# A change to a kernel

A Trainium2 kernel in raw Bass. Each change is traced through the code before it is run; then its result is given, and at the end why.

## The inputs

From the reference program:

~~~python
kernel_name = 'mk_xattn_seq_d1_seqx_r8_48d724'
~~~

The reference program's inputs, by name, type and shape:

~~~text
x: float32 [8, 256, 128]
ctx_768: float32 [8, 1601, 96]
L0_xattn_wq1: float32 [128, 1024]
L0_xattn_wk1: float32 [128, 1024]
L0_xattn_wv1: float32 [128, 1024]
L0_xattn_wo1: float32 [1024, 128]
L0_xattn_bo1: float32 [128]
L0_xattn_g1: float32 [128]
L0_xattn_b1: float32 [128]
L0_xattn_wq2: float32 [128, 1024]
L0_xattn_wk2: float32 [96, 1024]
L0_xattn_wv2: float32 [96, 1024]
L0_xattn_wo2: float32 [1024, 128]
L0_xattn_bo2: float32 [128]
L0_xattn_g2: float32 [128]
L0_xattn_b2: float32 [128]
L0_xattn_w_ff1: float32 [128, 1024]
L0_xattn_b_ff1: float32 [1024]
L0_xattn_w_ff2: float32 [512, 128]
L0_xattn_b_ff2: float32 [128]
L0_xattn_g3: float32 [128]
L0_xattn_b3: float32 [128]
~~~

## The kernel

This version passes the check below. Parts that the changes do not touch are left out, as marked.

~~~python
from contextlib import ExitStack
import concourse.bass as bass
from concourse import mybir
F32 = mybir.dt.float32
F32R = mybir.dt.float32r
ACT = mybir.ActivationFunctionType
ALU = mybir.AluOpType
AX = mybir.AxisListType
P = 128
AUG = 96
EPS = 1e-5
PAIR = 2
NSB = 3
NPS = 4
WARM_UP = 13
LEAD_PE = 3
LEAD_ACT = 2
# ... lines 18 to 27 left out
        self.W = PAIR * self.SQ
# ... lines 29 to 32 left out
        self.CT = -(-self.SK // P)
# ... lines 34 to 36 left out
def count(value):
    return max(value, 0) if isinstance(value, int) else value
class Stage:
    def __init__(self, name, nt, krows, last_rows, drows, qrows, ahead, nq, mx_groups):
        self.name = name
        self.nt = nt
        self.krows = krows
        self.lrows = [P] * (nt - 1) + [last_rows]
# ... lines 45 to 47 left out
        self.nq = nq
        self.mx_groups = mx_groups
    def bank(self, g, t):
        return (g * self.nt + t) % NSB
    def slot(self, hp, t):
        return (hp * self.nt + t) % NPS
class Pair:
    def __init__(self, b, bs, hp, np_):
        self.b, self.bs, self.hp, self.np_ = b, bs, hp, np_
        self.g = b * np_ + hp
    def next(self, n, last_b):
        if self.hp + n < self.np_:
            return Pair(self.b, self.bs, self.hp + n, self.np_)
        if last_b:
            return None
        return Pair(self.b + 1, self.bs + 1, self.hp + n - self.np_, self.np_)
def build(nc, x, ctx, w, out):
    sh = Shapes(x, ctx, w["wq1"], w["w_ff1"])
    B, SQ, D, H, NP_, QT, W, CT, DC = sh.B, sh.SQ, sh.D, sh.H, sh.NP, sh.QT, sh.W, sh.CT, sh.DC
    NSLAB, HC, FC, HD = sh.NSLAB, sh.HC, sh.FC, sh.HD
    SCALE = float(sh.DH) ** -0.5
    SKP = CT * P
# ... lines 70 to 73 left out
    SELF = Stage("self", QT, [P] * QT, P, P, P, 4, 4, 2)
    CROSS = Stage("cross", CT, [P] * CT, sh.CLAST, DC + 1, DC, 2, 4, 16)
    STAGES = (SELF, CROSS)
    with ExitStack() as stack:
# ... lines 78 to 80 left out
        def sem(name):
            return stack.enter_context(nc.semaphore(name))
# ... lines 83 to 89 left out
        zeros = sb("zeros", [P, CT, 1])
# ... lines 91 to 107 left out
        zn_hi = sb("zn_hi", [P, 2, QT, P], F32R)
        zn_lo = sb("zn_lo", [P, 2, QT, P], F32R)
        craw = sb("craw", [P, CT, DC])
        ct_hi = sb("ct_hi", [DC + 1, 2, SKP], F32R)
# ... lines 112 to 115 left out
        cn_hi = sb("cn_hi", [P, 2, CT, DC + 2], F32R)
        cn_lo = sb("cn_lo", [P, 2, CT, DC + 2], F32R)
        cn_end = sb("cn_end", [P, 2, DC + 2], F32R)
        q_hi = sb("q_hi", [P, 4, W], F32R)
        q_lo = sb("q_lo", [P, 4, W], F32R)
        p_32 = sb("p_32", [P, NPS, W])
        p_hi = sb("p_hi", [P, NPS, W], F32R)
        p_lo = sb("p_lo", [P, NPS, W], F32R)
        mxp = sb("mxp", [P, 4, 4, 4])
        negm = sb("negm", [P, 4, 4], F32R)
        u_sb = sb("u_sb", [P, 2, W])
# ... lines 127 to 132 left out
        w2 = sb("w2", [P, FC, D])
        def flat(t):
            return t.rearrange("p a c -> p (a c)")[:, 0:SKP]
        x_old = a_both.rearrange("p a h c -> p a (h c)")[:, :, 0:SKP]
        x_stat = [x_old[:, 0], x_old[:, 1], x_new[:, 0], x_new[:, 1]]
# ... lines 138 to 143 stand in the diff
        banks = [stack.enter_context(nc.psum_tensor(f"bank{i}", [P, 512], F32)) for i in range(8)]
        s_ps = banks[0:3]
        u_ps = banks[3]
        mx_ps = banks[4:6]
        o_ps = banks[6]
# ... lines 149 to 156 left out
        gb_in = [sem(f"gb{i}_in") for i in (1, 2, 3)]
        x_in, x0_in, bias_in, consts, ctx_in, stored = (
            sem(n) for n in ("x_in", "x0_in", "bias_in", "consts", "ctx_in", "stored"))
        w_in = [sem(f"w{c}_in") for c in "qkv"]
        w_rest = [sem(f"w{c}_rest_in") for c in "qk"]
        wo_in, ff_in, mt_made, mt_step, bias_added = (
            sem(n) for n in ("wo_in", "ff_in", "mt_made", "mt_step", "bias_added"))
        w_ready, w_act, w_dve, a_ready, a_hi_done, a_lo_done, bm_set, ones_set = (
            sem(n) for n in ("w_ready", "w_act", "w_dve", "a_ready", "a_hi_done", "a_lo_done", "bm_set", "ones_set"))
        wt2_ready, wt2_dve, a2_ready, a2_hi_done, a2_lo_done, b_made, b_copied = (
            sem(n) for n in ("wt2_ready", "wt2_dve", "a2_ready", "a2_hi_done", "a2_lo_done", "b_made", "b_copied"))
        wr_ready, wr_done, wk_done, diff_done, d_ready, dhi_done, dlo_done, kap_ready, kap_done, qr_ready, qr_done = (
# ... lines 169 to 174 stand in the diff
        wff_ready, wff_hi, wff_lo = sem("wff_ready"), sem("wff_hi"), sem("wff_lo")
        LN = ("var_ready", "rstd_made", "stat_step", "row_step", "z_made", "zt_ready")
        S = {}
        for st in STAGES:
            S[st.name] = {n: sem(f"{st.name}_{n}") for n in (
                "scores_ready", "exp_done", "plo_done", "pv_done", "q_ready", "qhi_done", "qlo_done",
# ... lines 181 to 183 left out
        for st in STAGES:
            S[st.name]["mrow_in"] = [sem(f"{st.name}_mrow_in{k}") for k in range(st.nq)]
        FFN = {n: sem(f"ff_{n}") for n in LN}
        ff1_ready, gelu_done, act_done, ff2_ready, ff_added = (
            sem(n) for n in ("ff1_ready", "gelu_done", "act_done", "ff2_ready", "ff_added"))
        ffz_hi, ffz_lo = sem("ffz_hi"), sem("ffz_lo")
        PREP = 3
        FFN_POWER = (2, 3, 6)
        FFN_NORM = {(0, 6): ("sums", 0, (0, 1)), (0, 9): ("sums", 0, (2, 3)), (1, 6): ("var", 0, ()),
                    (1, 8): ("sums", 1, (0, 1)), (1, 10): ("sums", 1, (2, 3)), (2, 6): ("var", 1, ()),
                    (3, 4): ("rows", 0, (0,)), (3, 6): ("rows", 0, (1,)), (3, 8): ("rows", 0, (2,)),
                    (3, 10): ("rows", 0, (3,)), (4, 4): ("rows", 1, (0,)), (4, 6): ("rows", 1, (1,)),
                    (4, 8): ("rows", 1, (2,)), (4, 10): ("rows", 1, (3,)), (5, 4): ("sums", 2, (0, 1)),
                    (5, 6): ("sums", 2, (2, 3)), (5, 8): ("var", 2, ()), (7, 9): ("rows", 2, (0, 1)),
                    (7, 11): ("rows", 2, (2, 3))}
# ... lines 199 to 204 left out
        def tile_ahead(st, pr, t, n, last):
            nxt = pr.next((t + n) // st.nt, last)
            return (nxt, (t + n) % st.nt) if nxt else None
        def first_tiles(st, n):
            return [(Pair(0, 0, i // st.nt, NP_), i % st.nt) for i in range(n)]
# ... lines 210 to 214 left out
        B_ORDER = (0, 2, 1, 3)
# ... lines 216 to 226 left out
        def caught_up(hp, t):
            n = sum(sum(c) for c in CATCH_UP[:hp]) + sum(CATCH_UP[hp][:t])
            out = []
            for i in range(n, n + CATCH_UP[hp][t]):
                pr = C0.next(1 + i // 16, False)
                out.append(("mx", (pr, range(i % 16, i % 16 + 1))))
            return out
        def start(st):
            if st is CROSS:
                return [("q", (C0.next(1, False), prep_ps))]
# ... lines 237 to 240 left out
        def plan(st, pr, last):
            steps = [[] for _ in range(st.nt)]
            nxt = pr.next(st.ahead, last)
            prep = needs_prep(st, pr, last)
            first = isinstance(pr.b, int) and pr.b == 0
            if st is SELF:
                before = pr.next(st.ahead - 1, last)
# ... lines 248 to 251 left out
                if first and pr.hp == 0:
                    steps[0] += [("b", 0), ("b", 1)]
                    steps[1].append(("wt1", 5))
                if first and pr.hp == 1:
# ... lines 256 to 263 left out
                if last:
# ... lines 265 to 268 left out
                    for t in range(st.nt):
# ... lines 270 to 285 left out
            if first:
                for k in range(CT):
                    if (pr.hp, k) in CROSS_FIRST:
                        steps[k].append(CROSS_FIRST[pr.hp, k])
            after = pr.next(1, last)
            if after:
                for k in range(4):
                    steps[(1 if pr.g == 0 else 4 if pr.g < 3 or pr.hp == NP_ - 1 else 5) + k].append(("kap", (after, k)))
            if pr.g == 0:
                steps[5].append(("qr", (after, m_ps)))
# ... lines 296 to 311 left out
        CGROUPS = [range(0, 4), range(4, 8), range(8, CT_A), range(CT_A, CT)]
        DGROUPS = [range(0, 3), range(3, 7), range(7, CT_A), range(CT_A, CT)]
        DIFFS = ((CT_A, CT), (10, CT_A), (7, 10), (4, 7), (3, 4))
# ... lines 315 to 323 left out
        def m_row(pr):
            return slice(pr.hp % 2 * W, pr.hp % 2 * W + W)
# ... lines 326 to 331 left out
        SPLITS = [range(0, 3)] + [range(n, n + 2) for n in range(3, CT, 2)]
# ... lines 333 to 336 left out
        WT_PS = (s_ps[0], s_ps[1], s_ps[2], s_ps[0], u_ps, o_ps)
        A_PS = (m_ps, mx_ps[0], o_ps, mx_ps[1])
        def bank_view(bank, c, rows=P):
            return bank[0:rows, 0:4 * c].rearrange("p (h c) -> p h c", h=4)
# ... lines 341 to 349 left out
        gate_ps = [s_ps[0], mx_ps[0]]
        lin_ps = [s_ps[1], mx_ps[1]]
        ff2_ps = [s_ps[2], u_ps]
# ... lines 353 to 358 left out
        def load_context(sp, b):
            full = (CT - 1) * P
            one = isinstance(b, int)
            src = ctx[b] if one else ctx[bass.ds(b, 1)].rearrange("o s d -> (o s) d")
            sp.dma_start(craw[:, 0:CT - 1, :], src[0:full, :].rearrange("(t p) d -> p t d", p=P)).then_inc(ctx_in, 16)
            sp.dma_start(craw[0:sh.CLAST, CT - 1, :], src[full:sh.SK, :]).then_inc(ctx_in, 16)
            sp.dma_start(craw[sh.CLAST:P, CT - 1, :], src[full:full + TWICE, :]).then_inc(ctx_in, 16)
        def load_end(sp, b, kp):
            sp.wait_ge(S["cross"]["vlo_done"], (b + 1) * len(SPLITS))
            high, low, end = (t.bitcast(F32) for t in (cn_hi[:, kp, CT - 1, :], cn_lo[:, kp, CT - 1, :], cn_end[:, kp, :]))
# ... lines 369 to 371 left out
        def mrows(sp, st):
            s = S[st.name]
            def row(pr):
                if st is SELF:
                    sp.wait_ge(s["mx_read"], mx_count(st, pr) + st.mx_groups)
# ... lines 377 to 382 stand in the diff
                    if st is SELF:
                        dst = q_hi[AUG:AUG + 1, q, j * P:(j + 1) * P]
                    else:
                        dst = ct_hi[AUG:AUG + 1, pr.bs % 2, m_row(pr)][:, j * P:(j + 1) * P]
                    sp.dma_start(dst.bitcast(F32), negm[:, q, j:j + 1].bitcast(F32)).then_inc(s["mrow_in"][q], 16)
            def kap_rows(pr, n, parts=range(4)):
                sp.wait_ge(kap_done, 4 * pr.g + 2 * n + 2)
                if pr.g > 0:
                    sp.wait_ge(s["scores_ready"], (pr.g - 1) * CT + (7, CT)[n])
# ... lines 392 to 397 stand in the diff
                    sp.wait_ge(s["scores_ready"], (b * NP_ - 1) * CT + DGROUPS[n][-1] + 1)
                src = dk_hi[0:DC, dcols(n)].bitcast(F32).rearrange("p (o c) -> p o c", o=1).to_broadcast([DC, 2, dwidth(n)])
                for dst in parts:
                    sp.dma_start(dst[0:DC, :, dcols(n)].bitcast(F32), src).then_inc(d_in[n], 16)
            def body(pr, last):
# ... lines 403 to 406 left out
                        sp.wait_ge(d_ready, 4)
                    load_context(sp, pr.b + 1)
                if st is CROSS:
                    after = pr.next(1, last)
# ... lines 411 to 416 stand in the diff
                        d_rows(pr.b + 1, 1)
                    if after:
                        kap_rows(after, 0)
                    if after and pr.g == 0:
                        row(after)
                    if new:
                        d_rows(pr.b + 1, 2)
                    k = st.slot(pr.hp, CT - 1)
                    sp.wait_ge(s["exp_done"], (pr.g + 1) * CT)
                    sp.dma_start(p_lo[sh.CLAST:sh.CLAST + LEFT, k, :].bitcast(F32),
                                 p_hi[TWICE:sh.CLAST, k, :].bitcast(F32)).then_inc(s["prow_in"], 16)
                    if new:
                        d_rows(pr.b + 1, 3)
                    if after:
                        kap_rows(after, 1)
                    return
                nxt = pr.next(st.ahead, last)
# ... lines 434 to 448 left out
            for pr in ahead_pairs(st) if st is SELF else (C0,):
# ... lines 450 to 454 left out
                if st is SELF and pr.hp == 2:
                    for i, n in enumerate(("bo1", "bo2", "b_ff2")):
                        sp.dma_start(bo[:, i, :], w[n].rearrange("(o d) -> o d", o=1).to_broadcast([P, D])).then_inc(bias_in, 16)
# ... lines 458 to 489 left out
        def split_context(pool, b, kp, n):
            s, tiles = S["cross"], slice(SPLITS[n][0], SPLITS[n][-1] + 1)
# ... lines 492 to 494 left out
            nc.gpsimd.tensor_tensor(out=cn_hi[:, kp, tiles, 0:DC], in0=craw[:, tiles, :],
                                    in1=zeros[:, tiles, 0:1].to_broadcast([P, len(SPLITS[n]), DC]),
                                    op=ALU.add).then_inc(s["vhi_done"], 1)
            pool.wait_ge(s["vhi_done"], k + 1)
            nc.gpsimd.tensor_tensor(out=cn_lo[:, kp, tiles, 0:DC], in0=craw[:, tiles, :],
                                    in1=cn_hi[:, kp, tiles, 0:DC].bitcast(F32), op=ALU.subtract).then_inc(s["vlo_done"], 1)
        def difference_context(pool):
            pool.wait_ge(S["cross"]["ctx_ready"], 4)
            pool.wait_ge(S["cross"]["vlo_done"], len(SPLITS))
            for n, (t0, t1) in enumerate(((10, CT), (7, 10), (4, 7), (3, 4))):
                if n:
                    pool.wait_ge(diff_done, n)
                nc.gpsimd.tensor_tensor(out=craw[:, t0:t1, :], in0=craw[:, t0:t1, :], in1=craw[:, t0 - 3:t1 - 3, :],
                                        op=ALU.subtract).then_inc(diff_done, 1)
        def difference_transposed(pool, b):
            pool.wait_ge(c32_done, 4 * b)
            for n, (t0, t1) in enumerate(DIFFS):
                if n:
                    pool.wait_ge(c32_diff, len(DIFFS) * (b - 1) + n)
                nc.gpsimd.tensor_tensor(out=ct32_tiles(t0, t1), in0=ct32_tiles(t0, t1), in1=ct32_tiles(t0 - 3, t1 - 3),
                                        op=ALU.subtract).then_inc(c32_diff, 1)
        def high_difference(pool, b, n):
            pool.wait_ge(c32_diff, len(DIFFS) * b)
            t0, t1 = DGROUPS[n][0], DGROUPS[n][-1] + 1
            high, src = (t.rearrange("p (t c) -> p t c", c=P) for t in (dk_hi[0:DC, dcols(n)], ct32_tiles(t0, t1)))
            nc.gpsimd.tensor_tensor(out=high, in0=src, in1=zeros[0:DC, t0:t1, 0:1].to_broadcast([DC, t1 - t0, P]),
                                    op=ALU.add).then_inc(dhi_done, 1)
        def low_difference(pool, b, n):
            pool.wait_ge(dhi_done, 4 * b + n + 1)
            pool.wait_ge(kap_ready, 4 * (b * NP_ - 1) + n + 1)
            nc.gpsimd.tensor_tensor(out=dk_lo[0:DC, dcols(n)], in0=ct32_tiles(DGROUPS[n][0], DGROUPS[n][-1] + 1),
                                    in1=dk_hi[0:DC, dcols(n)].bitcast(F32), op=ALU.subtract).then_inc(dlo_done, 1)
        @block.gpsimd
        def _(pool):
            g = nc.gpsimd
            def power(s, c, k, n):
# ... lines 531 to 536 stand in the diff
                    if st is SELF and 4 <= pr.g < 4 + len(SPLITS):
                        split_context(pool, 0, 0, pr.g - 4)
                    if st is SELF and pr.g == 4 + len(SPLITS) + 4:
                        difference_context(pool)
                    if st is CROSS and not last and 1 <= pr.hp <= 5:
                        pool.wait_ge(s["pv_done"], pr.b * (NP_ * CT))
                        for n in (pr.hp - 1,) if pr.hp < 5 else (4, 5):
                            split_context(pool, pr.b + 1, (pr.bs + 1) % 2, n)
                        if pr.hp == PREP + 1:
                            difference_transposed(pool, pr.b + 1)
                        if pr.hp == 5:
                            for n in range(4):
                                high_difference(pool, pr.b + 1, n)
# ... lines 550 to 555 stand in the diff
                        power(S["cross"], 0, 0, QT)
                    if last and st is CROSS and pr.hp in FFN_POWER:
                        c = FFN_POWER.index(pr.hp)
                        power(FFN, c, c % 2, 4)
                    pool.wait_ge(s["out_read"], pr.g + 1)
                    if pr.hp == 0:
                        if not (isinstance(pr.b, int) and pr.b == 0):
# ... lines 563 to 565 left out
                        n = STAGES.index(st)
                        before = bo[:, n:n + 1, :].to_broadcast([P, QT, D])
# ... lines 568 to 579 left out
            g.affine_select(out=fold[:], in_=ident[:], compare_op=ALU.not_equal, fill=-1.0, base=-AUG,
# ... lines 581 to 585 left out
            g.memset(bm[AUG:AUG + 1, :, D:D + 1], 1.0).then_inc(bm_set, 1)
# ... lines 587 to 589 left out
            g.memset(ones0[AUG:AUG + 1].bitcast(F32), 1.0).then_inc(ones_set, 1)
# ... lines 591 to 598 left out
            g.memset(bm[AUG:AUG + 1, :, 0:D], 0.0).then_inc(bm_set, 1)
            pool.wait_ge(bm_set, 3)
            add_pairs(CROSS)
            for c in range(4):
# ... lines 603 to 606 left out
                g.tensor_tensor(out=v, in0=v, in1=bo[:, 2:3, :].to_broadcast([P, 4, D]),
                                op=ALU.add).then_inc(bias_added, 1)
        @block.scalar
        def _(act):
            def copy(dst, src):
                return nc.scalar.activation(dst, src, ACT.Copy)
            def context_group(n, b, kp, bank):
                s = S["cross"]
                act.wait_ge(s["ctx_ready"], b * 4 + n + 1)
                cols = slice(CGROUPS[n][0] * P, CGROUPS[n][0] * P + width(n))
                copy(ct_hi[0:DC, kp, cols], bank[0:DC, 0:width(n)]).then_inc(s["chi_done"], 1)
            def wt_copy(i):
                if by_act(i):
                    m, k = i // 2, i % 2
                    act.wait_ge(w_ready, W_ORDER.index(i) + 1)
                    copy(wt[:, m, 4 * k:4 * k + 4, :], bank_view(WT_PS[i], P)).then_inc(w_act, 1)
            def a_high(i):
                act.wait_ge(a_ready, i + 1)
                copy(a_heads(a_hi, i, P), bank_view(A_PS[i], P)).then_inc(a_hi_done, 1)
            def d_high(n, b, bank):
                if b == 0 and n == 0:
# ... lines 628 to 633 stand in the diff
            def query_rest(pr, bank):
                act.wait_ge(qr_ready, pr.g + 1)
                for hh in range(PAIR):
                    i = copy(q_lo[DC:P, pr.hp % CROSS.nq, hh * SQ:hh * SQ + SQ], bank[QROWS * hh:QROWS * hh + QROWS, 0:SQ])
                i.then_inc(qr_done, 1)
            def b_copy(n):
                if n >= 4:
                    act.wait_ge(b_made, n + 1)
                    act.wait_ge(bm_set, 3)
                    copy(b_heads(n), bank_view(b_bank(n), D, DC)).then_inc(b_copied, 1)
            def scale_out(s, g):
                act.wait_ge(s["rden_made"], g + 1)
                act.wait_ge(s["pair_added"], count(g))
# ... lines 647 to 651 left out
            def z_parts(st, b, kp, bank):
                s = S[st.name]
                act.wait_ge(s["zt_ready"], b + 1)
                i = copy(zt_hi[:, kp, :], bank[:, 0:SQ])
                if st is SELF:
                    i = copy(zn_hi[:, kp, :, :], z[:, kp, 0:QT, :])
                i.then_inc(s["zhi_done"], 1)
            def queries(st, pr, bank):
                s = S[st.name]
                act.wait_ge(s["q_ready"], pr.g + 1)
                copy(q_hi[:, pr.hp % st.nq, :], bank[:]).then_inc(s["qhi_done"], 1)
            def attention(st):
                s = S[st.name]
                def u_copy(g, k):
                    act.wait_ge(s["pv_done"], (g + 1) * st.nt)
                    act.wait_ge(s["out_ready"], count(g - 1))
                    copy(u_sb[0:st.drows, k, :], u_ps[0:st.drows, :]).then_inc(s["u_copied"], 1)
                def exponentials(pr, t):
                    r, bank, k, kr = pr.g * st.nt + t, st.bank(pr.g, t), st.slot(pr.hp, t), st.krows[t]
                    act.wait_ge(s["scores_ready"], r + 1)
                    act.wait_ge(s["pv_done"], count(r - NPS + 1))
                    nc.scalar.activation(p_32[0:kr, k, :], s_ps[bank][0:kr, :], ACT.Exp, scale=SCALE)
                    nc.scalar.activation(p_hi[0:kr, k, :], s_ps[bank][0:kr, :], ACT.Exp,
                                         scale=SCALE).then_inc(s["exp_done"], 1)
                def body(pr, last):
                    steps, nxt = plan(st, pr, last)
                    for t in range(st.nt):
                        if t == 0 and not (isinstance(pr.g, int) and pr.g == 0):
                            u_copy(pr.g - 1, (pr.hp - 1) % 2)
# ... lines 681 to 686 stand in the diff
                            if what == "prep":
                                context_group(arg, pr.b + 1, (pr.bs + 1) % 2, o_ps)
                            if what == "q":
                                queries(st, *arg)
# ... lines 691 to 708 left out
                            if what == "scale" and not (isinstance(pr.g, int) and pr.g < arg):
# ... lines 710 to 717 left out
                for pr, t in first_tiles(st, LEAD_ACT):
# ... lines 719 to 738 left out
            def high(c):
                act.wait_ge(FFN["zt_ready"], c + 1)
                copy(q_hi[:, c, :], t_ps[c][:]).then_inc(ffz_hi, 1)
            act.wait_ge(bias_in, 64)
            for c in range(4):
                if c >= 2:
                    high(c)
                for f in range(FC):
                    if (c, f) == (0, 2):
                        scale_out(S["cross"], B * NP_ - 1)
                    act.wait_ge(ff1_ready, 8 * c + 2 * f + 1)
                    act.wait_ge(act_done, count(FC * c + f - 1))
                    nc.scalar.activation(p_32[:, f % 2, :], gate_ps[f % 2][:], ACT.Gelu,
                                         bias=bff1[:, FC + f:FC + f + 1]).then_inc(gelu_done, 1)
        @block.vector
        def _(dve):
            v = nc.vector
            def d_low(n, b, bank):
# ... lines 757 to 762 stand in the diff
            def wr_copy(i):
                dve.wait_ge(wr_ready, i + 1)
                src = prep_ps[:].rearrange("p (h c) -> p h c", h=8)
                v.tensor_copy(a2_hi[:, 8 * i:8 * i + 8, DC:P], src[:, :, 0:QROWS])
                v.tensor_copy(wq_r[:, 8 * i:8 * i + 8, :], src[:, :, QROWS:sh.DH]).then_inc(wr_done, 1)
# ... lines 768 to 770 left out
            def wt_copy(i):
                if not by_act(i):
                    m, k = i // 2, i % 2
                    dve.wait_ge(w_ready, W_ORDER.index(i) + 1)
                    v.tensor_copy(wt[:, m, 4 * k:4 * k + 4, :], bank_view(WT_PS[i], P)).then_inc(w_dve, 1)
            def a_low(i):
                dve.wait_ge(a_hi_done, i + 1)
                v.tensor_tensor(out=a_heads(a_lo, i, P), in0=bank_view(A_PS[i], P),
                                in1=a_heads(a_hi, i, P).bitcast(F32), op=ALU.subtract).then_inc(a_lo_done, 1)
# ... lines 780 to 784 left out
            def a2_parts(i):
                k = A_ORDER[i]
                high, src = heads(a2_hi, k % 2, k // 2, DC), bank_view(prep_ps, DC)
                dve.wait_ge(a2_ready, i + 1)
                v.tensor_copy(high, src).then_inc(a2_hi_done, 1)
                dve.wait_ge(a2_hi_done, i + 1)
                v.tensor_tensor(out=heads(a2_lo, k % 2, k // 2, DC), in0=src, in1=high.bitcast(F32),
                                op=ALU.subtract).then_inc(a2_lo_done, 1)
# ... lines 793 to 797 left out
            def make_mt(parts):
# ... lines 799 to 802 left out
                for k, i in parts:
                    dve.wait_ge(mt_step, k + 1)
                    col = mt[:, k, AUG:AUG + 1]
# ... lines 806 to 826 left out
            def ln_rows(s, tiles, c, k, part=None):
# ... lines 828 to 831 left out
                for i in part:
                    v.tensor_scalar(z[:, k, i, :], tiles[i], mv[:, k, i, 0:1], rstd[:, k, i:i + 1],
                                    ALU.subtract, ALU.mult).then_inc(s["row_step"], 1)
                if part[-1] == n - 1:
                    dve.wait_ge(s["row_step"], c * n + n)
                    v.memset(z[:, k, 0:n, AUG:AUG + 1], 1.0).then_inc(s["z_made"], 1)
            def z_parts(st, b, kp, bank):
                s = S[st.name]
                dve.wait_ge(s["zhi_done"], b + 1)
                i = v.tensor_tensor(out=zt_lo[:, kp, :], in0=bank[:, 0:SQ],
                                    in1=zt_hi[:, kp, :].bitcast(F32), op=ALU.subtract)
                if st is SELF:
                    i = v.tensor_tensor(out=zn_lo[:, kp, :, :], in0=z[:, kp, 0:QT, :],
                                        in1=zn_hi[:, kp, :, :].bitcast(F32), op=ALU.subtract)
# ... lines 846 to 853 left out
            def add_batch(st, b):
                s = S[st.name]
                dve.wait_ge(s["pair_added"], (b + 1) * NP_)
                rows = xs[:, bass.ds(b * QT, QT), :]
                v.tensor_tensor(out=rows, in0=o_sum[:], in1=rows, op=ALU.add).then_inc(s["batch_added"], 1)
            def next_norm(st, hp, t):
                if st is SELF and (hp, t) == (0, 1):
                    ln_stats(S["cross"], row_tiles(0), 0, 0)
                if st is SELF and (hp, t) == (1, 1):
                    ln_rows(S["cross"], row_tiles(0), 0, 0)
                if st is CROSS and (hp, t) in FFN_NORM:
# ... lines 865 to 869 left out
                    if what == "rows":
                        ln_rows(FFN, chunk_tiles(c), c, c % 2, part)
            def w1_parts(k):
# ... lines 873 to 876 left out
                v.tensor_tensor(out=w1_lo[:, cols], in0=m_ps[:], in1=w1_hi[:, cols].bitcast(F32),
                                op=ALU.subtract).then_inc(wff_lo, 1)
# ... lines 879 to 882 left out
            def queries(st, pr, bank):
                s, k = S[st.name], pr.hp % st.nq
                dve.wait_ge(s["qhi_done"], pr.g + 1)
                v.tensor_tensor(out=q_lo[0:st.qrows, k, :], in0=bank[0:st.qrows, :],
                                in1=q_hi[0:st.qrows, k, :].bitcast(F32), op=ALU.subtract).then_inc(s["qlo_done"], 1)
            def maxima(st, pr, groups, mx=None):
                s, k = S[st.name], pr.hp % st.nq
                mx = mx or mx_banks[st]
# ... lines 891 to 897 stand in the diff
                                        negate=True).then_inc(s["mx_read"], 1)
                        continue
                    v.tensor_reduce(mxp[:, k, n // 4, n % 4:n % 4 + 1], mx[n % len(mx)][:, 0:MXW[n % 4]],
                                    AX.X, ALU.max).then_inc(s["mx_read"], 1)
                    if isinstance(pr.g, int) and pr.g == 0:
                        if n % 4 == 3:
                            dve.wait_ge(s["mx_read"], mx_count(st, pr) + n + 1)
                            v.tensor_reduce(negm[:, k, n // 4:n // 4 + 1], mxp[:, k, n // 4], AX.X, ALU.max,
                                            negate=True).then_inc(s["quarter_ready"], 1)
                    elif n == st.mx_groups - 1:
                        dve.wait_ge(s["mx_read"], mx_count(st, pr) + n + 1)
                        v.tensor_reduce(negm[:, k, :], mxp[:, k], AX.X, ALU.max, negate=True).then_inc(s["negm_ready"], 1)
            def attention(st):
# ... lines 911 to 916 stand in the diff
                def body(pr, last):
# ... lines 918 to 923 stand in the diff
                            if what == "z":
                                z_parts(st, pr.b + 1, (pr.bs + 1) % 2, z_bank[st])
                            if what == "prep":
                                context_copy(arg, pr.b + 1, o_ps)
# ... lines 928 to 948 left out
                                maxima(CROSS, *arg)
                            if what == "w1":
                                w1_parts(arg)
                            if what == "ffz":
                                ffz_parts(arg)
                            if what == "out" and not (isinstance(pr.g, int) and pr.g == 0):
                                denominators(st, pr.g - 1)
                        if t == 0 and pr.hp == 2 and not (isinstance(pr.b, int) and pr.b == 0):
                            add_batch(st, pr.b - 1)
                        if st is SELF and (pr.b, pr.hp, t) == (1, 6, 1):
                            wk_copy()
                        if st is CROSS and isinstance(pr.g, int) and pr.g == 0 and t == 8:
                            add_batch(SELF, B - 1)
                        if t == 1 and pr.hp == 1 and not last:
                            if st is SELF and isinstance(pr.b, int) and pr.b == 0:
                                dve.wait_ge(x_in, 16)
                            if st is CROSS and isinstance(pr.b, int):
                                dve.wait_ge(S["self"]["batch_added"], B)
                            ln_stats(s, row_tiles(pr.b + 1), pr.b + 1, (pr.bs + 1) % 2)
                        if st is SELF and t == 1 and pr.hp == 2 and not last:
                            ln_rows(s, row_tiles(pr.b + 1), pr.b + 1, (pr.bs + 1) % 2)
                        if st is CROSS and t == 6 and pr.hp in (2, 3) and not last:
                            part = range(pr.hp - 2, pr.hp - 1)
                            ln_rows(s, row_tiles(pr.b + 1), pr.b + 1, (pr.bs + 1) % 2, part)
# ... lines 973 to 983 left out
                for pr, t in first_tiles(st, LEAD_DVE):
                    low_part(pr, t)
# ... lines 986 to 994 left out
            def feed_forward():
                rows3 = chunk_tiles(3)
                def last_sums(part):
                    dve.wait_ge(S["cross"]["batch_added"], B)
# ... lines 999 to 1013 left out
            def low(c):
                dve.wait_ge(ffz_hi, c + 1)
                v.tensor_tensor(out=q_lo[:, c, :], in0=t_ps[c][:], in1=q_hi[:, c, :].bitcast(F32),
                                op=ALU.subtract).then_inc(ffz_lo, 1)
            def gated(c, between=()):
                dve.wait_ge(ff2_ready, count(c - 1))
                for f in range(FC):
                    dve.wait_ge(gelu_done, FC * c + f + 1)
                    dve.wait_ge(ff1_ready, 2 * (FC * c + f) + 2)
                    v.scalar_tensor_tensor(out=ffx(c)[:, f * 512:(f + 1) * 512], in0=lin_ps[f % 2][:],
                                           scalar=bff1[:, f:f + 1], in1=p_32[:, f % 2, :],
# ... lines 1025 to 1046 left out
        def _(pe):
            mm = nc.tensor.matmul
            def three(dst, k_hi, k_lo, m_hi, m_lo, first=True, last=True):
                mm(dst, k_hi, m_hi, start=first, stop=False)
                mm(dst, k_hi, m_lo, start=False, stop=False)
                return mm(dst, k_lo, m_hi, start=False, stop=last)
            def context_group(n, b, kp, bank):
                s = S["cross"]
# ... lines 1055 to 1072 left out
            def kap_fill(pr, n, bank):
# ... lines 1074 to 1079 left out
                if pr.g > 1 and n == 0:
                    pe.wait_ge(S["cross"]["out_read"], pr.g - 1)
                    if pr.hp == NP_ - 2 and pr.b < B - 1:
                        pe.wait_ge(S["cross"]["zlo_done"], pr.b + 2)
# ... lines 1084 to 1086 left out
            def query_rest(pr, bank):
                if pr.g == 0:
                    pe.wait_ge(S["self"]["out_read"], B * NP_ - 4)
                else:
                    pe.wait_ge(kap_done, 4 * max(pr.g, 2))
                    if pr.g >= 2:
                        pe.wait_ge(S["cross"]["qlo_done"], pr.g + 1)
# ... lines 1094 to 1140 left out
            def prep_copied(pr):
# ... lines 1142 to 1147 left out
                if what == "ctx":
                    pe.wait_ge(S["cross"]["chi_done"], i + 1)
# ... lines 1150 to 1155 left out
                if what == "cz":
                    pe.wait_ge(S["cross"]["zlo_done"], 1)
# ... lines 1158 to 1180 left out
            def b_fill(n):
                k, rows = B_ORDER[n % 4], P if n < 4 else DC
# ... lines 1183 to 1200 left out
                for j in range(4):
                    c = 4 * half + j
                    ins = mm(bank_view(b_bank(n), D, rows)[:, j, :], wt[r, 2, c, 0:rows], wo[r, c, :],
# ... lines 1204 to 1214 left out
            def outputs(st, g, hp, n_queries):
                s = S[st.name]
                pe.wait_ge(s["u_copied"], g + 1)
                pe.wait_ge(s["out_read"], count(g))
# ... lines 1219 to 1235 left out
            def queries(st, pr, bank, n_back=None):
                s, kp = S[st.name], pr.bs % 2
                if pr.hp < st.ahead:
                    pe.wait_ge(s["zlo_done"], pr.b + 1)
                pe.wait_ge(s["qlo_done"], count(pr.g) if n_back is None else n_back)
                if st is CROSS:
                    pe.wait_ge(s["out_read"], count(pr.g - st.ahead - 1))
# ... lines 1243 to 1246 left out
                for hh in range(PAIR):
                    dst = bank[:, hh * SQ:(hh + 1) * SQ]
                    h = pr.hp * PAIR + hh
                    zh, zl = zt_hi[:, kp, :], zt_lo[:, kp, :]
                    mm(dst, ah_all[:, h, :], zh, start=True, stop=False)
                    mm(dst[0:st.qrows], al_all[:, h, 0:st.qrows], zh, start=False, stop=False)
                    ins = mm(dst, ah_all[:, h, :], zl, start=False, stop=True)
                ins.then_inc(s["q_ready"], 1)
            def maxima(st, pr, groups, mx=None):
                s, kp, k = S[st.name], pr.bs % 2, pr.hp % st.nq
                mx = mx or mx_banks[st]
                for n in groups:
# ... lines 1259 to 1262 left out
                    pe.wait_ge(s["mx_read"], count(mx_count(st, pr) + n + 1 - len(mx)))
# ... lines 1264 to 1268 left out
                    else:
                        c, x0, xw = n // 4 * P, MX0[n % 4], MXW[n % 4]
                        ins = mm(mx[n % len(mx)][:, 0:xw], q_hi[0:DC, k, c:c + P], ct_hi[0:DC, kp, x0:x0 + xw],
                                 start=True, stop=True)
                    ins.then_inc(s["mx_ready"], 1)
            def attention(st):
                s = S[st.name]
# ... lines 1276 to 1282 stand in the diff
                    c = slice(t * P, (t + 1) * P)
                    if st is SELF:
                        mm(dst[:], zt_hi[:, kp, c], q_hi[:, k, :], start=True, stop=False)
                        mm(dst[:], zt_hi[:, kp, c], q_lo[:, k, :], start=False, stop=False)
                        mm(dst[:], zt_lo[:, kp, c], q_hi[:, k, :], start=False, stop=True).then_inc(s["scores_ready"], 1)
                        return
                    if t == 0:
                        pe.wait_ge(qr_done, pr.g + 1)
                    if t in (0, 7):
                        pe.wait_ge(kap_in[t // 7], 16 * KAP_DMAS * (pr.g + 1))
                    if pr.hp == 0:
# ... lines 1294 to 1306 stand in the diff
                    dst = u_ps[0:st.drows, :]
                    if t == 0:
                        pe.wait_ge(s["u_copied"], count(pr.g))
                        if st is CROSS and pr.hp == 0:
                            pe.wait_ge(s["vlo_done"], (pr.b + 1) * len(SPLITS))
                    pe.wait_ge(s["exp_done"], pr.g * st.nt + t + 1)
                    if st is CROSS and t == CT - 1:
# ... lines 1314 to 1320 stand in the diff
                        return
                    if st is SELF:
                        vh, vl = zn_hi[:, kp, t, :], zn_lo[:, kp, t, :]
                    else:
# ... lines 1325 to 1331 stand in the diff
                    for t in range(st.nt):
                        ahead = tile_ahead(st, pr, t, LEAD_PE, last)
                        if ahead:
                            scores(*ahead)
                        after, late = [], []
                        for what, arg in steps[t]:
                            if what == "z":
                                z_transposed(st, pr.b + 1, (pr.bs + 1) % 2, nxt.g + 1, pr.g, z_bank[st])
                            if what == "prep":
                                if arg == 0:
                                    pe.wait_ge(s["out_read"], pr.g)
                                context_group(arg, pr.b + 1, (pr.bs + 1) % 2, o_ps)
# ... lines 1344 to 1351 left out
                            if what == "q":
                                if st is SELF:
                                    prep_copied(pr)
                                    if isinstance(pr.g, int) and pr.g == 0:
# ... lines 1356 to 1362 left out
                            if what == "cmx":
                                if arg[1][0] == 0:
                                    pe.wait_ge(s["mx_read"], B * NP_ * st.mx_groups)
                                    pe.wait_ge(S["cross"]["qlo_done"], 1)
                                maxima(CROSS, arg[0], arg[1][0:1])
                                after.append(("cmx", (arg[0], arg[1][1:2])))
# ... lines 1369 to 1373 left out
                            if what in ("wt", "a", "ctx", "wr", "d", "kap", "cz") and st is SELF:
                                after.append((what, arg))
                            if what == "out" and not (isinstance(pr.g, int) and pr.g == 0):
                                args = (pr.g - 1, (pr.hp - 1) % NP_, nxt.g + 1 if nxt else B * NP_)
                                if st is SELF:
                                    after.append(("out", args))
                                else:
                                    if isinstance(pr.g, int) and pr.g == 1:
# ... lines 1382 to 1387 left out
                        for what, arg in after:
# ... lines 1389 to 1406 left out
                            if what == "out":
                                if isinstance(pr.g, int) and pr.g == 1:
# ... lines 1409 to 1414 left out
                else:
                    pe.wait_ge(S["self"]["exp_done"], B * NP_ * QT)
# ... lines 1417 to 1441 left out
            def feed_forward():
                pe.wait_ge(S["cross"]["exp_done"], B * NP_ * CT)
# ... lines 1444 to 1456 left out
            def transposed(c):
                pe.wait_ge(FFN["z_made"], c + 1)
                if c < 2:
                    pe.wait_ge(S["cross"]["out_read"], B * NP_ - 1)
                    pe.wait_ge(ffz_lo, c)
                else:
                    pe.wait_ge(S["cross"]["out_read"], B * NP_)
# ... lines 1464 to 1466 left out
            def first(c, part=range(FC)):
                pe.wait_ge(ffz_lo, c + 1)
                for f in part:
                    pe.wait_ge(act_done, count(FC * c + f - 1))
# ... lines 1471 to 1473 left out
            def second(c):
                pe.wait_ge(act_done, FC * (c + 1))
                pe.wait_ge(ff_added, count(c - 1))
# ... lines 1477 to 1511 left out
~~~

## The check

Each version is built for the chip and then run in the instruction-level simulator with its race detector on. The run must end, and the outputs must be finite and agree with the reference within bounds. A version can fail by a data race, a semaphore race, a deadlock, NaN or inf, wrong values, a read of memory that it has not written, or a refusal by the build. The simulator fills memory that was never written with NaN and refuses most reads of bytes that still belong to an earlier tile. The race detector takes semaphore waits and drains, with what follows from them, as order. Queue order serves between TensorE's matmuls and transposes, except in the row-tile case below; on another engine it does not order a compute instruction's write after an earlier compute instruction's read, whatever the distance. It also counts as data races, when nothing orders them, two engines on one PSUM bank and 32-partition quadrant, reads included; two matmuls from different row tiles of one tiling mode into one bank and quadrant; and two Pool instructions in which different Q7 cores both read or both write the same 16 partitions, the cores being counted from each operand's start partition. A wait on an engine's compute instruction covers its earlier compute instructions. Most reads of SBUF or PSUM bytes last written under another tensor's name are refused, padding included.

## Change 1, to the kernel above

~~~diff
--- before.py
+++ after.py
@@ -138,6 +138,23 @@
         kap = flat(wt[:, 0:2].rearrange("p a c d -> p a (c d)")).bitcast(F32R)
         dk_hi = flat(raw[:, 1:3]).bitcast(F32R)
         dk_lo = flat(w1[:])
+        mb = [t.rearrange("p a q c -> p (a q c)").bitcast(F32) for t in (zn_hi, zn_lo)]
+        FAN = 8
+        POOL_LO = (9, 11)
+        plo_pool = sem("plo_pool")
+        def low_count(pr, t):
+            return pr.g * (CT - len(POOL_LO)) + t + 1 - sum(p <= t for p in POOL_LO)
+        def by_block(bank):
+            return bank[:].rearrange("p (j c) -> p j c", j=4)
+        def by_query(rows):
+            return rows.rearrange("p (c j) -> p j c", j=4)
+        def rows_in(st, pr):
+            if st is SELF:
+                return (pr.g // st.nq + 1) * 64
+            return (pr.g // st.nq + 1) * 16 + (48 if pr.g % st.nq < PLAIN else 0)
+        PLAIN = 2
+        SEED_BY = ('dve', 'dve', 'dve')
+        SEED_STEP = {0: 9, 1: 10, 2: 11}
         CT_A = 11
         ct32 = wt.rearrange("p a c d -> p (a c d)")[0:DC, SKP:SKP + CT_A * P]
         ct32_end = sb("ct32_end", [DC, (CT - CT_A) * P])
@@ -169,6 +186,9 @@
             sem(n) for n in ("wr_ready", "wr_done", "wk_done", "diff_done", "d_ready", "dhi_done", "dlo_done",
                              "kap_ready", "kap_done", "qr_ready", "qr_done"))
         c32_done, c32_diff = sem("c32_done"), sem("c32_diff")
+        seeded = [sem(f"seeded{t}") for t in range(NSB)]
+        mb_in = [sem(f"mb_in{k}") for k in range(2)]
+        mb_first = [sem(f"mb_first{k}") for k in range(2)]
         kap_in = [sem(f"kap_in{n}") for n in range(2)]
         d_in = [sem(f"d_in{n}") for n in range(4)]
         end_in = sem("end_in")
@@ -377,6 +397,10 @@
                 elif not (isinstance(pr.g, int) and pr.g == 0):
                     sp.wait_ge(s["negm_ready"], pr.g)
                 q = pr.hp % st.nq
+                if st is CROSS and pr.g >= PLAIN:
+                    dst = ct_hi[AUG:AUG + 1, pr.bs % 2, m_row(pr)]
+                    sp.dma_start(dst.bitcast(F32), negm[:, q, :].bitcast(F32)).then_inc(s["mrow_in"][q], 16)
+                    return
                 for j in range(4):
                     if st is CROSS and isinstance(pr.g, int) and pr.g == 0:
                         sp.wait_ge(s["quarter_ready"], j + 1)
@@ -392,6 +416,14 @@
                 for i in parts:
                     sp.dma_start(x_stat[i][DC:P, KAP_IN[n]].bitcast(F32),
                                  kap[QROWS * i:QROWS * i + QROWS, KAP_IN[n]].bitcast(F32)).then_inc(kap_in[n], 16)
+            def spread_row(pr):
+                sp.wait_ge(s["mrow_in"][pr.hp % st.nq], rows_in(st, pr))
+                dst, first = mb[pr.g % 2], P // FAN
+                src = ct_hi[AUG:AUG + 1, pr.bs % 2, m_row(pr)].bitcast(F32).rearrange("p (o c) -> p o c", o=1).to_broadcast([1, first, W])
+                sp.dma_start(dst[0:first], src).then_inc(mb_first[pr.g % 2], 16)
+                sp.wait_ge(mb_first[pr.g % 2], 16 * (pr.g // 2))
+                src = dst[0:first].rearrange("p (o c) -> p o c", o=1).to_broadcast([first, FAN - 1, W])
+                sp.dma_start(dst[first:P], src).then_inc(mb_in[pr.g % 2], 16)
             def d_rows(b, n, parts=(x_old, x_new)):
                 sp.wait_ge(dhi_done, 4 * b + n + 1)
                 if b > 0:
@@ -411,6 +443,8 @@
                     new = pr.hp == NP_ - 1 and not last
                     if after and pr.g > 0:
                         row(after)
+                    if after and after.g >= PLAIN:
+                        spread_row(after)
                     if new:
                         load_end(sp, pr.b + 1, (pr.bs + 1) % 2)
                         d_rows(pr.b + 1, 0)
@@ -531,6 +565,11 @@
                 pool.wait_ge(s["var_ready"], c + 1)
                 g.tensor_tensor(out=rstd[:, k, 0:n], in0=veps[:, k, 0:n], in1=mhalf[:, 0:n],
                                 op=ALU.pow).then_inc(s["rstd_made"], 1)
+            def low_part(pr, t):
+                s, k = S["cross"], CROSS.slot(pr.hp, t)
+                pool.wait_ge(s["exp_done"], pr.g * CT + t + 1)
+                g.tensor_tensor(out=p_lo[:, k, :], in0=p_32[:, k, :], in1=p_hi[:, k, :].bitcast(F32),
+                                op=ALU.subtract).then_inc(plo_pool, 1)
             def add_pairs(st):
                 s = S[st.name]
                 def body(pr, last):
@@ -550,6 +589,9 @@
                     if st is CROSS and not last and pr.hp == 6:
                         for n in range(4):
                             low_difference(pool, pr.b + 1, n)
+                    if st is CROSS:
+                        for t in POOL_LO:
+                            low_part(pr, t)
                     if not last and pr.hp == 0:
                         power(s, pr.b + 1, (pr.bs + 1) % 2, QT)
                     if last and st is SELF and pr.hp == 0:
@@ -628,6 +670,10 @@
                     act.wait_ge(wk_done, 1)
                 act.wait_ge(d_ready, b * 4 + n + 1)
                 copy(dk_hi[0:DC, dcols(n)], bank[0:DC, 0:dwidth(n)]).then_inc(dhi_done, 1)
+            def seed_scores(pr, t):
+                act.wait_ge(mb_in[pr.g % 2], 16 * (pr.g // 2))
+                act.wait_ge(S["cross"]["exp_done"], pr.g * CT + t - NSB + 1)
+                copy(by_block(s_ps[CROSS.bank(pr.g, t)]), by_query(mb[pr.g % 2])).then_inc(seeded[t], 1)
             def kap_copy(pr, n, bank):
                 act.wait_ge(kap_ready, 4 * pr.g + n + 1)
                 copy(kap[:, dcols(n)], bank[:, 0:dwidth(n)]).then_inc(kap_done, 1)
@@ -681,6 +727,11 @@
                         ahead = tile_ahead(st, pr, t, LEAD_ACT, last)
                         if ahead:
                             exponentials(*ahead)
+                        after = pr.next(1, last)
+                        if st is CROSS and after and after.g >= PLAIN:
+                            n = t + LEAD_ACT + NSB - CT
+                            if n >= 0 and n < NSB and SEED_BY[n] == "act":
+                                seed_scores(after, n)
                         for what, arg in steps[t]:
                             if what == "z":
                                 z_parts(st, pr.b + 1, (pr.bs + 1) % 2, z_bank[st])
@@ -757,6 +808,10 @@
                 dve.wait_ge(dhi_done, b * 4 + n + 1)
                 v.tensor_tensor(out=dk_lo[0:DC, dcols(n)], in0=bank[0:DC, 0:dwidth(n)],
                                 in1=dk_hi[0:DC, dcols(n)].bitcast(F32), op=ALU.subtract).then_inc(dlo_done, 1)
+            def seed_scores(pr, t):
+                dve.wait_ge(mb_in[pr.g % 2], 16 * (pr.g // 2))
+                dve.wait_ge(S["cross"]["exp_done"], pr.g * CT + t - NSB + 1)
+                v.tensor_copy(by_block(s_ps[CROSS.bank(pr.g, t)]), by_query(mb[pr.g % 2])).then_inc(seeded[t], 1)
             def context_copy(n, b, bank):
                 dve.wait_ge(S["cross"]["chi_done"], b * 4 + n + 1)
                 v.tensor_copy(ct32_tiles(CGROUPS[n][0], CGROUPS[n][-1] + 1), bank[0:DC, 0:width(n)]).then_inc(c32_done, 1)
@@ -891,7 +946,7 @@
                 for n in groups:
                     dve.wait_ge(s["mx_ready"], mx_count(st, pr) + n + 1)
                     if n == 0:
-                        dve.wait_ge(s["mrow_in"][k], count(pr.g // st.nq * 64))
+                        dve.wait_ge(s["mrow_in"][k], count(pr.g // st.nq * 64) if st is SELF or pr.g < st.nq else rows_in(st, pr) - 16)
                     if st is SELF:
                         src = mx[n % len(mx)][:].rearrange("p (j k) -> p j k", j=QT)
                         v.tensor_reduce(negm[:, k, QT * n:QT * n + QT], src, AX.X, ALU.max,
@@ -911,6 +966,8 @@
                 s = S[st.name]
                 def low_part(pr, t):
                     k, kr = st.slot(pr.hp, t), st.lrows[t]
+                    if st is CROSS and t in POOL_LO:
+                        return
                     dve.wait_ge(s["exp_done"], pr.g * st.nt + t + 1)
                     v.tensor_tensor(out=p_lo[0:kr, k, :], in0=p_32[0:kr, k, :], in1=p_hi[0:kr, k, :].bitcast(F32),
                                     op=ALU.subtract).then_inc(s["plo_done"], 1)
@@ -918,6 +975,11 @@
                     steps, nxt = plan(st, pr, last)
                     for t in range(st.nt):
                         ahead = tile_ahead(st, pr, t, LEAD_DVE, last)
+                        after = pr.next(1, last)
+                        if st is CROSS and after and after.g >= PLAIN:
+                            for n in range(NSB):
+                                if t == SEED_STEP[n] and SEED_BY[n] == "dve":
+                                    seed_scores(after, n)
                         if ahead:
                             low_part(*ahead)
                         for what, arg in steps[t]:
@@ -1276,7 +1338,7 @@
                 def scores(pr, t):
                     kp, k = pr.bs % 2, pr.hp % st.nq
                     if t == 0:
-                        pe.wait_ge(s["mrow_in"][k], (pr.g // st.nq + 1) * 64)
+                        pe.wait_ge(s["mrow_in"][k], rows_in(st, pr))
                         pe.wait_ge(s["qlo_done"], pr.g + 1)
                     pe.wait_ge(s["exp_done"], count(pr.g * st.nt + t - NSB + 1))
                     dst = s_ps[st.bank(pr.g, t)]
@@ -1294,13 +1356,15 @@
                         for n in range(4):
                             if t == DGROUPS[n][0]:
                                 pe.wait_ge(d_in[n], 16 * D_DMAS * (pr.b + 1))
-                    if t < NSB:
+                    if t < NSB and pr.g < PLAIN:
                         mm(dst[:], ones0[:], ct_hi[:, kp, m_row(pr)], start=True, stop=False)
+                    if t < NSB and pr.g >= PLAIN:
+                        pe.wait_ge(seeded[t], pr.g - PLAIN + 1)
                     for part, q in enumerate((q_hi, q_lo)):
                         for hh in range(PAIR):
                             h = slice(hh * SQ, hh * SQ + SQ)
                             ins = mm(dst[:, h], x_stat[2 * hh + part][:, c], q[:, k, h], start=False, stop=(part, hh) == (1, 1),
-                                     skip_group_check=t >= NSB)
+                                     skip_group_check=t >= NSB or pr.g >= PLAIN)
                     ins.then_inc(s["scores_ready"], 1)
                 def values(pr, t):
                     kp, k, kr = pr.bs % 2, st.slot(pr.hp, t), st.krows[t]
@@ -1314,7 +1378,7 @@
                         if pr.hp == 0:
                             pe.wait_ge(end_in, 48 * (pr.b + 1))
                         mm(dst, cn_hi[:, kp, t, 0:DC + 1], p_hi[:, k, :], start=False, stop=False)
-                        pe.wait_ge(s["plo_done"], (pr.g + 1) * CT)
+                        pe.wait_ge(s["plo_done"], low_count(pr, t))
                         pe.wait_ge(s["prow_in"], 16 * (pr.g + 1))
                         n = sh.CLAST + LEFT
                         mm(dst, cn_end[0:n, kp, 0:DC + 1], p_lo[0:n, k, :], start=False, stop=True).then_inc(s["pv_done"], 1)
@@ -1325,7 +1389,10 @@
                         vh, vl = cn_hi[0:kr, kp, t, 0:DC + 1], cn_lo[0:kr, kp, t, 0:DC + 1]
                     mm(dst, vh, p_hi[0:kr, k, :], start=t == 0, stop=False)
                     mm(dst, vl, p_hi[0:kr, k, :], start=False, stop=False)
-                    pe.wait_ge(s["plo_done"], pr.g * st.nt + t + 1)
+                    if st is CROSS and t in POOL_LO:
+                        pe.wait_ge(plo_pool, pr.g * len(POOL_LO) + POOL_LO.index(t) + 1)
+                    else:
+                        pe.wait_ge(s["plo_done"], low_count(pr, t) if st is CROSS else pr.g * st.nt + t + 1)
                     mm(dst, vh, p_lo[0:kr, k, :], start=False, stop=t == st.nt - 1).then_inc(s["pv_done"], 1)
                 def body(pr, last):
                     steps, nxt = plan(st, pr, last)
~~~

### Trace

**1. The hunks, in order.**
- Setup: `mb` views `zn_hi`/`zn_lo` as two [P, 512] buffers. It adds `plo_pool`, `low_count`, `rows_in`, `PLAIN = 2`, `SEED_STEP`, and `POOL_LO = (9, 11)`.
- New semaphores: `seeded[3]`, `mb_in[2]`, `mb_first[2]`.
- SP `row`: one DMA of [P, 4] into `ct_hi` row 96 for g >= 2.
- SP `spread_row`: fans that row to 16 partitions of `mb`, then to 112 more; called in the cross body.
- Pool `low_part`: `p_lo` of tiles 9 and 11, called in each cross body before `power` and the `out_read` wait.
- ACT `seed_scores` and its call: unused, since `SEED_BY` is all "dve".
- DVE `seed_scores`: writes score banks at t = 9, 10, 11. DVE `low_part` skips tiles 9 and 11.
- DVE `maxima`: new `mrow_in` count.
- PE: `rows_in` waits, no ones matmul from g = 2, a `seeded` wait, new `plo_done`/`plo_pool` waits.

**2. Sizes.** `SPLITS` starts with range(0, 3) and goes on in twos. The pool uses indices 0 to 5, so there are six and CT = 13. A `by_block` bank is 512 wide, so W = 512, SQ = 256 and QT = 2. `zn_hi` holds 2·2·128 = 512 words per partition, so `mb` fits exactly.

**3. Row counts.** Are the `mrow_in` numbers right? Slot 0 gets 64 from g = 0, then 16 each from g = 4 and g = 8. `rows_in` gives 64, 80, 96. Slot 2 gives 16, 32. The DVE wait at g = 4 is 80 − 16 = 64, and at g = 6 is 32 − 16 = 16. All agree with the earlier rows.

**4. Layout.** `negm[:, q, :]` to one row puts query j·128 + c at c·4 + j. `by_query` reads "p (c j) -> p j c", which restores the order. The fan is 16 + 16·7 = 128 partitions with equal contents, so the row order inside it does not matter.

**5. Fan order.** Does the second DMA read what the first has not landed? `sp.wait_ge(mb_first[pr.g % 2], 16 * (pr.g // 2))` asks 16 at g = 2 and 32 at g = 4, the full count. The Trainium skill's DMA page requires exactly such a completion wait between dependent DMAs. Overwriting row 96 at g = 4 follows that same wait for g = 2.

**6. Seeds.** The bank is (13g + t) % 3. Seed n of pair g+1 uses the bank of tile 10 + n of pair g. The wait is 13(g+1) + n − 2 = 13g + 11 + n, exactly that tile's exponentials. PE waits `seeded[t]` >= g − 1, which is 1 at g = 2. Does the matmul add to DVE data? The Trainium skill's PSUM page says VectorE writes leave the written bits alone and a matmul without the start flag adds where the bit is set. The full-bank start matmuls of g = 0 and 1 set them, and no printed cross line clears them later, so the seed is kept.

**7. Low-part counts.** DVE gives 11 `plo_done` per pair. `low_count` at t = 8 is 11g + 9, at t = 10 is 11g + 10, at t = 12 is 11g + 11. `plo_pool` asks 2g + 1 at tile 9 and 2g + 2 at tile 11. Slot reuse is ordered: ACT waits `pv_done` before overwriting, and PE waited on the pool before that. The counts close.

**8. Can the pool reach its low parts in time?** The pool's work is serial by pair. Its body for pair g does `low_part` for 9 and 11, then waits `pool.wait_ge(s["out_read"], pr.g + 1)`, then adds the pair. Pair g's output is handled in body g+1 (the "out" step with `pr.g - 1`), so in an ordinary pair the pool is free again in body g+1, provided that step is early; its position is in left-out lines. At hp = 6, `low_difference` waits four `kap_ready` of the next pair, filled at t = 5 to 8, before tile 9. That order closes.

**9. A batch start, hp = 0 with b >= 1.** After the `out_read` wait stands `if pr.hp == 0: if not (isinstance(pr.b, int) and pr.b == 0):` with three lines left out. What must be there? The first pair of a batch restarts `o_sum` from `bo` (`before = bo[...]`). `o_sum` is one buffer, read by DVE in `add_batch` as `in0=o_sum[:]`, which increments `batch_added`. The branch excludes only batch 0, which is the shape of a wait for that increment; without it, the passing version would have nothing printed to order the restart.

**10. When does DVE do that?** `if t == 0 and pr.hp == 2 and not (... pr.b == 0): add_batch(st, pr.b - 1)`. So batch b−1 is added in DVE's body for hp = 2. Pool body hp = 0 of batch b cannot finish earlier. Before the change this was harmless: PE did not need the pool for hp = 1's values.

**11. Follow batch 1.** Pool is in body hp = 0 awaiting `add_batch`. Its `low_part` for hp = 1 comes in the next body and is not issued. PE reaches `values(hp 1, 9)` and stops at `pe.wait_ge(plo_pool, pr.g * len(POOL_LO) + ... + 1)`. Then `pv_done` stops after tile 8 of hp 1. ACT, for tile 0 of hp 2, waits `count(r - NPS + 1)`, that is r − 3 completed tiles, whose last is tile 13 − 4 = 9 of hp 1. It cannot pass that wait.

**12. Does DVE still get to `add_batch`?** `low_part(*ahead)` for (hp 2, 0) waits on those exponentials. With any positive `LEAD_DVE` it is issued in body hp 1. Even with a lead of 0 it stands in body hp 2 at t = 0 ahead of the `add_batch` line. So DVE waits ACT, ACT waits PE, PE waits Pool, Pool waits DVE: a closed cycle, on every schedule.

**13. Does it apply?** B must exceed 1: four feed-forward chunks of 512 rows give 2048 rows, or 8 batches of 256, and the code has many `pr.b + 1` paths. Batch 0 escapes.

**14. Remaining places.** `mb` first overwrites `zn` after `negm` of cross pair 2, whose maxima follow the self values on PE if they are issued in the cross stage; `CATCH_UP` is left out. The seeds at g = 1 need that `negm` before DVE step 9, also unseen.

**15. Weighing.** The counts, layouts and seeds close. The moved low parts sit behind a pool wait served only in DVE body hp = 2, while hp = 1's values need them. The three left-out pool lines are inferred, but `o_sum` needs such a wait. The forecast is a hang in the second cross batch.

Verdict before the run: it deadlocks (chance of passing: 7 in 100).

### Result

The version deadlocked.

~~~text
DeadlockException: Deadlock detected!
simulate(): machine quiescent with 12 timeline(s) still parked — deadlock:
  Core 0: DVE waits for PE, PE waits for PL, PL waits for DVE.
  Core 0: DVE is stuck at I-11450 (TensorReduce, kernel.py:955): cross_mx_ready (Sem203) is 188 and must be >= 189. PE I-20646 (Matmult, kernel.py:1333) would add 1, but comes 8 instructions after I-20634, where PE is stuck; 835 more instructions would add to it.
  Core 0: PE is stuck at I-20634 (Matmult, kernel.py:1396): plo_pool (Sem100) is 18 and must be >= 19. PL I-2452 (TensorTensor, kernel.py:571) would add 1, but comes 5 instructions after I-2442, where PL is stuck; 109 more instructions would add to it.
  Core 0: PL is stuck at I-2442 (TensorTensor, kernel.py:613): cross_batch_added (Sem213) is 0 and must be >= 1. DVE I-11471 (TensorTensor, kernel.py:913) would
~~~

## Trying a fix

Steps 9 to 12 found this cycle. In the message, PE's `plo_pool` 19 is pair 9, tile 9, and PL's `cross_batch_added` 1 is the restart of pair 8. The supplier, `add_batch`, must leave DVE body hp = 2; DVE's line, cut short, names PE's missing `cross_mx_ready`.

~~~diff
--- before.py
+++ after.py
@@ -1016,5 +1016,5 @@
                             if what == "out" and not (isinstance(pr.g, int) and pr.g == 0):
                                 denominators(st, pr.g - 1)
-                        if t == 0 and pr.hp == 2 and not (isinstance(pr.b, int) and pr.b == 0):
+                        if t == 0 and pr.hp == (1 if st is CROSS else 2) and not (isinstance(pr.b, int) and pr.b == 0):
                             add_batch(st, pr.b - 1)
                         if st is SELF and (pr.b, pr.hp, t) == (1, 6, 1):
~~~

In body 9, t = 0, DVE now needs only `pair_added` 8. The kap fill in PE body 8 already demands `out_read` 8, so Pool can supply it, then restart pair 8 and reach pair 9's low parts. The increment count stays the same, and the self stage keeps its place. Left-out scale positions, later batches and a data race hidden by the early stop remain the risks; they look smaller than the cure. Chance of passing: 77 in 100.

The patched version passed the check.

The passing run confirms that the cross add, one pair earlier, breaks the circle. It cures the fault; the patched version was not run on a chip. "DVE's line, cut short" is false: that line is whole, and the cut falls in Pool's. The patch gives up a pair's slack between Pool's last add of a batch and DVE's. Pool's low parts of pair hp = 1, issued before the batch wait, are another place, untested.

## Why change 1 failed

The rule comes from the code and the message: in-order queues may not stand in a circle of waits. Before the change DVE made every `p_lo`, so PE's values for hp = 1 did not wait on Pool's body hp = 0, and the late add at `pr.hp == 2` was harmless. The Trainium skill's page on debugging hangs names unsatisfiable waits as a cause, so a chip would hang too (not run).

The trace in hindsight. The forecast was right; steps 9 to 11 decided it. The path through ACT in step 12 stands in the code, but DVE does not get as far as that wait: it stops sooner and waits for PE directly, at `cross_mx_ready` 189 = 11·16 + 13, group 12 of pair 11.

Step 9 inferred the left-out pool wait; the message confirms it as `cross_batch_added`. Step 13's 8 batches also hold: 188 + 1 + 835 = 1024 = 16·64, and 18 + 1 + 109 = 128 = 2·64, so 64 pairs; Pool parked in pair 8's body, at the wait for the first added batch, gives 8 pairs a batch.

Step 14's two doubts rested on left-out lines. The patched version keeps those lines and passes, which settles them in the simulator only.

To carry over. When work that one engine consumes per tile is moved into another engine's in-order stream, list the waits already standing in that stream before it. Check, above all where a wait occurs only at some pairs, such as the first pair of a later batch, that no increment they need stands, directly or through another engine, behind the consumer's own wait.
